# Edge-logits stage: edge-attribute loads, one-hot timing, and the early/late split of the source gathers

A Trainium2 kernel in raw Bass, reviewed for correctness before it was run.

## The reference

~~~python
import numpy as np
import jax
import jax.numpy as jnp
def _softmax(x, axis=-1):
    return jax.nn.softmax(x, axis=axis)
def _gelu(x):
    return jax.nn.gelu(x, approximate=True)
def _silu(x):
    return jax.nn.silu(x)
def _sigmoid(x):
    return jax.nn.sigmoid(x)
def _layernorm(x, axis=-1, eps=1e-05):
    m = jnp.mean(x, axis=axis, keepdims=True)
    v = jnp.var(x, axis=axis, keepdims=True)
    return (x - m) / jnp.sqrt(v + eps)
def _scatter_add(tgt, idx, src, axis=0):
    return tgt.at[idx].add(src)
def _segment_sum(src, seg, n):
    return jax.ops.segment_sum(src, seg, n)
kernel_name = 'mk_gps_d1_gnn_r8_19e832'
def setup_inputs(seed: int=0):
    np.random.seed(seed)
    _w = jnp.asarray
    def _rec_inputs():
        import jax
        import jax.numpy as jnp
        _gk = jax.random.key(seed)
        x = -0.0003713 + 1 * jax.random.normal(jax.random.fold_in(_gk, 1), (6250, 256), jnp.float32)
        src = jax.random.randint(jax.random.fold_in(_gk, 2), (100000,), 0, 6250, jnp.int32)
        dst = jnp.minimum((6250 * jax.random.uniform(jax.random.fold_in(_gk, 3), (100000,)) ** 2.0).astype(jnp.int32), 49999)
        _o = jnp.argsort(dst, stable=True)
        src = src[_o]
        dst = dst[_o]
        edge_attr_3 = -1.09012e-05 + 0.99985 * jax.random.normal(jax.random.fold_in(_gk, 11), (100000, 3), jnp.float32)
        return (x, src, dst, edge_attr_3)
    x, src, dst, edge_attr_3 = _rec_inputs()
    def _L0_gnn_setup():
        import jax, jax.numpy as jnp
        import numpy as np
        N = 6250
        E = 50000
        IN = 256
        H = 8
        D = 32
        EF = 3
        key = jax.random.key(seed)
        ks = jax.random.split(key, 8)
        x = jax.random.normal(ks[0], (N, IN), dtype=jnp.float32)
        edge_index = jax.random.randint(ks[1], (2, E), 0, N, dtype=jnp.int64)
        edge_attr = jax.random.normal(ks[2], (E, EF), dtype=jnp.float32)
        W = jax.random.normal(ks[3], (H * D, IN), dtype=jnp.float32) * np.float32(np.sqrt(2.0 / (IN + H * D)))
        a_src = jax.random.normal(ks[4], (H, D), dtype=jnp.float32) * np.float32(np.sqrt(2.0 / (H + D)))
        a_dst = jax.random.normal(ks[5], (H, D), dtype=jnp.float32) * np.float32(np.sqrt(2.0 / (H + D)))
        edge_W = jax.random.normal(ks[6], (H * D, EF), dtype=jnp.float32) * np.float32(np.sqrt(2.0 / (EF + H * D)))
        edge_b = jnp.zeros((H * D,), dtype=jnp.float32)
        bias = jnp.zeros((H * D,), dtype=jnp.float32)
        return {'x': x, 'W': W, 'a_src': a_src, 'a_dst': a_dst, 'edge_W': edge_W, 'edge_b': edge_b, 'bias': bias, 'edge_attr': edge_attr, 'edge_index': edge_index}
    _L0_gnn_all = _L0_gnn_setup()
    _L0_gnn_in = {k: v for k, v in _L0_gnn_all.items() if k in ('W', 'a_src', 'a_dst', 'edge_W', 'edge_b', 'bias')}
    del _L0_gnn_all
    def _L0_mix_setup():
        import jax, jax.numpy as jnp
        import numpy as np
        DIM = 256
        HEADS = 4
        DIM_HEAD = 32
        NUM_MEM = 4
        HIDDEN = HEADS * DIM_HEAD
        SCALE = DIM_HEAD ** (-0.5)
        def rmsnorm(x, g):
            n = jnp.linalg.norm(x, axis=-1, keepdims=True)
            return x / jnp.maximum(n, 1e-12) * g * x.shape[-1] ** 0.5
        key = jax.random.key(seed)
        ks = jax.random.split(key, 8)
        B, N = (4, 2048)
        return {'x': jax.random.normal(ks[0], (B, N, DIM), jnp.float32), 't': jax.random.normal(ks[1], (B,), jnp.float32), 'w_qkv': jax.random.normal(ks[2], (DIM, 3 * HIDDEN), jnp.float32) * 0.02, 'mem_kv': jax.random.normal(ks[3], (2, HEADS, DIM_HEAD, NUM_MEM), jnp.float32), 'w_out': jax.random.normal(ks[4], (HIDDEN, DIM), jnp.float32) * 0.02, 'b_out': jnp.zeros((DIM,), jnp.float32), 'g_out': jnp.ones((DIM,), jnp.float32), 'g_pre': jnp.ones((DIM,), jnp.float32)}
    _L0_mix_all = _L0_mix_setup()
    _L0_mix_in = {k: v for k, v in _L0_mix_all.items() if k in ('t', 'w_qkv', 'mem_kv', 'w_out', 'b_out', 'g_out', 'g_pre')}
    del _L0_mix_all
    def _L0_ffn_setup():
        import jax, jax.numpy as jnp
        import numpy as np
        B, S, D, H, E, K = (8, 1024, 256, 1024, 8, 2)
        key = jax.random.key(seed)
        ks = jax.random.split(key, 7)
        s_in = 1.0 / np.sqrt(D)
        s_hid = 1.0 / np.sqrt(H)
        return {'x': jax.random.normal(ks[0], (B, S, D), dtype=jnp.float32), 'Wg': jax.random.uniform(ks[1], (E, D), jnp.float32, -s_in, s_in), 'bg': jax.random.uniform(ks[2], (E,), jnp.float32, -s_in, s_in), 'W1': jax.random.uniform(ks[3], (E, H, D), jnp.float32, -s_in, s_in), 'b1': jax.random.uniform(ks[4], (E, H), jnp.float32, -s_in, s_in), 'W2': jax.random.uniform(ks[5], (E, D, H), jnp.float32, -s_hid, s_hid), 'b2': jax.random.uniform(ks[6], (E, D), jnp.float32, -s_hid, s_hid)}
    _L0_ffn_all = _L0_ffn_setup()
    _L0_ffn_in = {k: v for k, v in _L0_ffn_all.items() if k in ('Wg', 'bg', 'W1', 'b1', 'W2', 'b2')}
    del _L0_ffn_all
    return {'x': x, 'src': src, 'dst': dst, 'edge_attr_3': edge_attr_3, 'L0_gnn_W': _L0_gnn_in['W'], 'L0_gnn_a_src': _L0_gnn_in['a_src'], 'L0_gnn_a_dst': _L0_gnn_in['a_dst'], 'L0_gnn_edge_W': _L0_gnn_in['edge_W'], 'L0_gnn_edge_b': _L0_gnn_in['edge_b'], 'L0_gnn_bias': _L0_gnn_in['bias'], 'L0_mix_t': _L0_mix_in['t'], 'L0_mix_w_qkv': _L0_mix_in['w_qkv'], 'L0_mix_mem_kv': _L0_mix_in['mem_kv'], 'L0_mix_w_out': _L0_mix_in['w_out'], 'L0_mix_b_out': _L0_mix_in['b_out'], 'L0_mix_g_out': _L0_mix_in['g_out'], 'L0_mix_g_pre': _L0_mix_in['g_pre'], 'L0_ffn_Wg': _L0_ffn_in['Wg'], 'L0_ffn_bg': _L0_ffn_in['bg'], 'L0_ffn_W1': _L0_ffn_in['W1'], 'L0_ffn_b1': _L0_ffn_in['b1'], 'L0_ffn_W2': _L0_ffn_in['W2'], 'L0_ffn_b2': _L0_ffn_in['b2']}
def reference(x, src, dst, edge_attr_3, L0_gnn_W, L0_gnn_a_src, L0_gnn_a_dst, L0_gnn_edge_W, L0_gnn_edge_b, L0_gnn_bias, L0_mix_t, L0_mix_w_qkv, L0_mix_mem_kv, L0_mix_w_out, L0_mix_b_out, L0_mix_g_out, L0_mix_g_pre, L0_ffn_Wg, L0_ffn_bg, L0_ffn_W1, L0_ffn_b1, L0_ffn_W2, L0_ffn_b2):
    import jax
    import jax.numpy as jnp
    def _L0_gnn_ref(x, W, a_src, a_dst, edge_W, edge_b, bias, edge_attr, edge_index):
        import jax, jax.numpy as jnp
        import numpy as np
        N = 6250
        E = 50000
        IN = 256
        H = 8
        D = 32
        EF = 3
        n = x.shape[0]
        h = (x @ W.T).reshape(n, H, D)
        src, dst = (edge_index[0], edge_index[1])
        h_src = h[src]
        h_dst = h[dst]
        alpha = jnp.einsum('ehd,hd->eh', h_src, a_src) + jnp.einsum('ehd,hd->eh', h_dst, a_dst)
        enc = jax.nn.relu(edge_attr @ edge_W.T + edge_b).reshape(-1, H, D)
        alpha = alpha + jnp.sum(enc * h_dst, axis=-1)
        alpha = jnp.where(alpha >= 0, alpha, 0.2 * alpha)
        amax = jax.ops.segment_max(alpha, dst, num_segments=n)
        ex = jnp.exp(alpha - amax[dst])
        denom = jax.ops.segment_sum(ex, dst, num_segments=n)
        attn = ex / jnp.maximum(denom[dst], 1e-10)
        out = jax.ops.segment_sum(h_src * attn[..., None], dst, num_segments=n)
        return out.reshape(n, H * D) + bias
    def _L0_mix_ref(x, t, w_qkv, mem_kv, w_out, b_out, g_out, g_pre):
        import jax, jax.numpy as jnp
        import numpy as np
        DIM = 256
        HEADS = 4
        DIM_HEAD = 32
        NUM_MEM = 4
        HIDDEN = HEADS * DIM_HEAD
        SCALE = DIM_HEAD ** (-0.5)
        def rmsnorm(x, g):
            n = jnp.linalg.norm(x, axis=-1, keepdims=True)
            return x / jnp.maximum(n, 1e-12) * g * x.shape[-1] ** 0.5
        b, n, c = x.shape
        xn = rmsnorm(x, g_pre)
        qkv = xn @ w_qkv
        q, k, v = jnp.split(qkv, 3, axis=-1)
        def to_heads(z):
            return z.reshape(b, n, HEADS, DIM_HEAD).transpose(0, 2, 3, 1)
        q, k, v = map(to_heads, (q, k, v))
        mk = jnp.broadcast_to(mem_kv[0], (b, HEADS, DIM_HEAD, NUM_MEM))
        mv = jnp.broadcast_to(mem_kv[1], (b, HEADS, DIM_HEAD, NUM_MEM))
        k = jnp.concatenate([mk, k], axis=-1)
        v = jnp.concatenate([mv, v], axis=-1)
        q = jax.nn.softmax(q, axis=-2) * SCALE
        k = jax.nn.softmax(k, axis=-1)
        context = jnp.einsum('bhdn,bhen->bhde', k, v)
        out = jnp.einsum('bhde,bhdn->bhen', context, q)
        out = out.transpose(0, 3, 1, 2).reshape(b, n, HIDDEN)
        out = rmsnorm(out @ w_out + b_out, g_out)
        return out + x
    def _L0_ffn_ref(x, Wg, bg, W1, b1, W2, b2):
        import jax, jax.numpy as jnp
        import numpy as np
        B, S, D, H, E, K = (8, 1024, 256, 1024, 8, 2)
        gate_scores = jnp.einsum('bsd,ed->bse', x, Wg) + bg
        topk_scores, topk_idx = jax.lax.top_k(gate_scores, K)
        topk_probs = jax.nn.softmax(topk_scores, axis=-1)
        combine = jnp.sum(topk_probs[..., None] * jax.nn.one_hot(topk_idx, E, dtype=x.dtype), axis=-2)
        out = jnp.zeros_like(x)
        for e in range(E):
            h = jax.nn.relu(jnp.einsum('bsd,hd->bsh', x, W1[e]) + b1[e])
            y = jnp.einsum('bsh,dh->bsd', h, W2[e]) + b2[e]
            out = out + combine[..., e:e + 1] * y
        return out
    edge_index = jnp.stack([src, dst])
    xn = _layernorm(x, axis=-1)
    x = x + _L0_gnn_ref(xn, L0_gnn_W, L0_gnn_a_src, L0_gnn_a_dst, L0_gnn_edge_W, L0_gnn_edge_b, L0_gnn_bias, edge_attr_3, edge_index) + _L0_mix_ref(xn[None], L0_mix_t, L0_mix_w_qkv, L0_mix_mem_kv, L0_mix_w_out, L0_mix_b_out, L0_mix_g_out, L0_mix_g_pre)[0]
    x = x + _L0_ffn_ref(_layernorm(x, axis=-1)[None], L0_ffn_Wg, L0_ffn_bg, L0_ffn_W1, L0_ffn_b1, L0_ffn_W2, L0_ffn_b2)[0]
    return x
_drawn_inputs = setup_inputs
def setup_inputs(seed=0):
    import zlib
    import numpy as np
    out = dict(_drawn_inputs(seed))
    spreads = {'L0_gnn_edge_b': (0.0, 0.1),
     'L0_gnn_bias': (0.0, 0.1),
     'L0_mix_b_out': (0.0, 0.1),
     'L0_mix_g_out': (1.0, 0.2),
     'L0_mix_g_pre': (1.0, 0.6)}
    factors = {'L0_mix_w_qkv': 8.0,
     'L0_mix_mem_kv': 8.0,
     'L0_mix_w_out': 8.0,
     'L0_ffn_bg': 3.627,
     'L0_ffn_b1': 8.0,
     'L0_ffn_b2': 8.0}
    for name, (base, spread) in spreads.items():
        noise = np.random.default_rng([zlib.crc32(name.encode()), seed]).standard_normal(out[name].shape)
        drawn = base * np.exp(spread * noise) if base else spread * noise
        out[name] = jnp.asarray(drawn.astype(out[name].dtype))
    for name, factor in factors.items():
        out[name] = (out[name] * factor).astype(out[name].dtype)
    return out
~~~

## The kernel before

This version passed the check below.

Parts that the change does not touch are left out, as marked.

~~~python
from contextlib import ExitStack
import concourse.bass as bass
from concourse import mybir
F32 = mybir.dt.float32
BF16 = mybir.dt.bfloat16
I32 = mybir.dt.int32
U32 = mybir.dt.uint32
ALU = mybir.AluOpType
ACT = mybir.ActivationFunctionType
AX = mybir.AxisListType
P = 128
N, C = 6250, 256
E = 100000
H, D = 8, 32
HW = D + 1
ROW = H * HW
NT = -(-N // P)
NPAD = NT * P
NLAST = N - (NT - 1) * P
ETILES = -(-E // P)
ER = 7
EP = 112
EROWS = EP * ER
EFULL = E // (ER * P)
EREST = E - EFULL * ER * P
CH = 16
CT = -(-(ETILES + NT - 1) // CH)
V = CH * CT
VC = -(-V // P)
VPAD = VC * P
NOWHERE = 7000
BIG = 1e30
EPS = 1e-5
MH, MD, MEM = 4, 32, 4
MHID = MH * MD
QW = 3 * MHID
NE = 8
HID = 1024
BROWS = NE * (HID + C) // P
NB = (2 * NPAD + NE * (P - 1)) // P + 1
NW = C + 2 * H
BS = 8
NBLK = V // BS
SLOTS = 4
EARLY = 24
G = 7
R = 8
assert NBLK % SLOTS == 0 and EARLY % SLOTS == 0 and (NBLK + SLOTS) * BS <= VPAD
assert NT % G == 0 and NT % R == 1 and V % BS == 0 and ETILES + NT - 1 <= V and ETILES < EROWS
class Ctx:
    pass
def allocators(nc, ctx):
    def sb(name, shape, dt=F32):
        return ctx.enter_context(nc.sbuf_tensor(name, shape, dt))
    def ps(name, shape, dt=F32):
        return ctx.enter_context(nc.psum_tensor(name, shape, dt))
    used = []
    def sem(name):
        used.append(nc.alloc_semaphore(name))
        return used[-1]
    def give_back():
        if used:
            nc.clear_and_free_semaphores(used)
            nc.all_engine_barrier()
    ctx.callback(give_back)
    return sb, ps, sem
def chain(eng, sem):
    count = [0]
    def link(ins):
        count[0] += 1
        ins.then_inc(sem, 1)
        eng.wait_ge(sem, count[0])
    return link
def node_tiles(eng, k, j):
    words = [eng.value_load(k.nt_words[0:1, bass.ds(j * (BS // 4) + w, 1)]) for w in range(BS // 4)]
    return [((words[b // 4] >> (6 * (b % 4))) & 63).with_bounds(min_val=0, max_val=NT - 1) for b in range(BS)]
def heads(ap, width=D):
    return ap.rearrange("p (h d) -> p h d", d=width)
def moments(nc, link, stats, mv, ready):
    even, odd = stats[:, :, 1], stats[:, :, 4]
    link(nc.vector.tensor_tensor(mv[:, :, 0], even, odd, ALU.subtract))
    link(nc.vector.tensor_scalar(mv[:, :, 0], mv[:, :, 0], 0.5, None, ALU.mult))
    link(nc.vector.tensor_tensor(mv[:, :, 1], mv[:, :, 0], mv[:, :, 0], ALU.mult))
    link(nc.vector.tensor_tensor(mv[:, :, 0], stats[:, :, 2], stats[:, :, 5], ALU.add))
    link(nc.vector.scalar_tensor_tensor(mv[:, :, 1], mv[:, :, 0], 1.0 / C, mv[:, :, 1], ALU.mult, ALU.add))
    link(nc.vector.tensor_tensor(mv[:, :, 0], even, odd, ALU.add))
    nc.vector.tensor_scalar(mv[:, :, 0], mv[:, :, 0], 0.5, None, ALU.mult).then_inc(ready, 1)
def edge_tables(nc, k):
    with ExitStack() as ctx:
        sb, ps, sem = allocators(nc, ctx)
        dst_in = sb("dst_in", [EP, ER * P], I32)
        src_in = sb("src_in", [EP, ER * P], I32)
        ea_in = sb("ea_in", [EP, ER * P * 3])
        iota_i = sb("iota_i", [P, VPAD], I32)
        nt_row = sb("nt_row", [1, VPAD], I32)
        words_f = sb("words_f", [1, VPAD // 4])
        iota_v = sb("iota_v", [P, VPAD])
        iota_e = sb("iota_e", [P, ER])
        iota_s = sb("iota_s", [P, VC])
        last_tile = sb("last_tile", [EP, ER], I32)
        ends_at = sb("ends_at", [EP, ER])
        passed = sb("passed", [EP, VPAD])
        passed_b = sb("passed_b", [EP, VPAD], BF16)
        ones_b = sb("ones_b", [P, 1], BF16)
        et_raw = sb("et_raw", [P, VC])
        et_f = sb("et_f", [P, VC])
        et_u = sb("et_u", [P, VC], U32)
        nt_f = sb("nt_f", [P, VC])
        nt_i = sb("nt_i", [P, VC], I32)
        nt_base = sb("nt_base", [P, VC])
        dst_g = sb("dst_g", [P, VC, P], I32)
        src_g = sb("src_g", [P, VC, P], I32)
        ea_g = sb("ea_g", [P, VC, P * 3])
        local = sb("local", [P, VC, P])
        local_c = sb("local_c", [P, VC, P])
        local_b = sb("local_b", [P, VC, P], BF16)
        key = sb("key", [P, VC, P])
        src_f = sb("src_f", [P, VC, P])
        ea_rest = sb("ea_rest", [P, VC, 3, P])
        ea_parts = sb("ea_parts", [P, VC, 3, 3, P], BF16)
        ew_t = sb("ew_t", [3, C])
        ew_33 = sb("ew_33", [3, ROW])
        ew_rest = sb("ew_rest", [3, ROW])
        ew_parts = sb("ew_parts", [3, 3, ROW], BF16)
        eb_in = sb("eb_in", [1, C])
        eb_33 = sb("eb_33", [1, ROW])
        eb_rest = sb("eb_rest", [1, ROW])
        eb_parts = sb("eb_parts", [1, 3, ROW], BF16)
        ps_et = ps("ps_et", [P, 512])
        ps_local = ps("ps_local", [P, 2, 512])
        ps_src = ps("ps_src", [P, 2, 512])
        padded, edges_in, edge_w_in = sem("padded"), sem("edges_in"), sem("edge_w_in")
        tables_out, iotas = sem("tables_out"), sem("iotas")
        passed_ready, et_counted, et_ready = sem("passed_ready"), sem("et_counted"), sem("et_ready")
        gathered = [sem(f"gathered{i}") for i in range(3)]
        dve_step, pool_step = sem("et_dve_step"), sem("et_pool_step")
        nt_out, row_in, locals_ready, parts_ready = sem("nt_out"), sem("row_in"), sem("locals_ready"), sem("parts_ready")
        turned, cols_ready, vt_out, w_split, w_out, w_rows = (
            sem("turned"), sem("cols_ready"), sem("vt_out"), sem("w_split"), sem("w_out"), sem("w_rows"))
        block = ctx.enter_context(nc.Block())
        @block.sync
        def _(sp):
            with nc.allow_non_contiguous_dma("a small weight and a short list are read across"):
# ... lines 144 to 147 left out
                for buf, src, w in ((dst_in, k.dst, 1), (src_in, k.src, 1),
                                    (ea_in, k.edge_attr.rearrange("e f -> (e f)"), 3)):
                    sp.dma_start(buf[0:EFULL, :], src[0:full * w].rearrange("(p n) -> p n", p=EFULL)).then_inc(edges_in, 16)
                    sp.dma_start(buf[EFULL:EFULL + 1, 0:EREST * w],
                                 src[full * w:E * w].rearrange("(a n) -> a n", a=1)).then_inc(edges_in, 16)
                sp.wait_ge(edges_in, 96)
                for buf, out in ((dst_in, k.dst_rows), (src_in, k.src_rows), (ea_in, k.ea_rows)):
                    sp.dma_start(out.rearrange("(p r) e -> p (r e)", r=ER), buf[:, :]).then_inc(tables_out, 16)
                sp.wait_ge(w_split, 2)
# ... lines 157 to 159 left out
                for j in range(3):
                    for f in range(3):
                        r = 9 * j + 3 * f
                        sp.dma_start(k.enc_w[r:r + 3, :], k.ew_rows[j, f:f + 1, :].to_broadcast([3, ROW])).then_inc(w_rows, 16)
                sp.dma_start(k.enc_w[27:30, :], k.eb_rows[:, :]).then_inc(w_rows, 16)
                sp.wait_ge(et_ready, 1)
# ... lines 166 to 172 left out
                for c in range(VC):
                    sp.dma_start(k.ea_parts[:, c * P:(c + 1) * P, :].rearrange("r v e -> v r e"),
                                 ea_parts[:, c].rearrange("p f i e -> p (f i) e")).then_inc(vt_out, 16)
                sp.wait_ge(w_rows, 160)
                sp.wait_ge(row_in, 16)
                sp.wait_ge(vt_out, 16 * (2 + VC))
        @block.gpsimd
        def _(pool):
            link = chain(pool, pool_step)
            nc.gpsimd.memset(dst_in[:, :], NOWHERE).then_inc(padded, 1)
            nc.gpsimd.memset(src_in[:, :], 0).then_inc(padded, 1)
            nc.gpsimd.memset(ea_in[:, :], 0.0).then_inc(padded, 1)
            nc.gpsimd.memset(ones_b[:, :], 1.0).then_inc(iotas, 1)
            link(nc.gpsimd.iota(iota_i[:, :], [[1, VPAD]], 0, 0))
# ... lines 187 to 201 left out
        def _(dve):
# ... lines 203 to 247 left out
            ea_v = ea_g[:, :, :].rearrange("p c (e f) -> p c f e", f=3)
            link(nc.vector.tensor_copy(ea_parts[:, :, :, 0, :], ea_v))
            link(nc.vector.tensor_tensor(ea_rest[:, :, :, :], ea_v, ea_parts[:, :, :, 0, :], ALU.subtract))
            link(nc.vector.tensor_copy(ea_parts[:, :, :, 1, :], ea_rest[:, :, :, :]))
            nc.vector.tensor_tensor(ea_parts[:, :, :, 2, :], ea_rest[:, :, :, :], ea_parts[:, :, :, 1, :],
                                    ALU.subtract).then_inc(parts_ready, 1)
            dve.wait_ge(row_in, 16)
# ... lines 255 to 482 left out
                    pe.wait_ge(w_node_ready, 1)
                for b in range(2):
                    last = nc.tensor.transpose(ps_w[:, b * P:(b + 1) * P], w_nat[:, b, a * P:(a + 1) * P], k.ident[:, :])
                last.then_inc(w_turned, 1)
            pe.wait_ge(blocks_ready, 1)
            pe.wait_ge(w_node_ready, 2)
            for a in range(2):
                for b in range(2):
                    last = nc.tensor.matmul(ps_w[:, C + 2 * H * a:C + 2 * H * (a + 1)], w_nat[:, b, a * P:(a + 1) * P],
                                            a_blocks[:, b, :], start=b == 0, stop=b == 1)
            last.then_inc(a_folded, 1)
            pe.wait_ge(w_node_ready, 4)
            pe.wait_ge(dve_step, 2)
            def turn_rows(t, g):
                pe.wait_ge(xn_ready, t + 1)
                pe.wait_ge(xt_ready, t + 1)
                for a in range(2):
                    last = nc.tensor.transpose(ps_t[g % 2][:, a * P:(a + 1) * P], xn[:, g % 4, a * P:(a + 1) * P], k.ident[:, :])
                last.then_inc(x_turned, 1)
            def products(t, s):
                pe.wait_ge(xt_ready, t + 3)
                pe.wait_ge(ps_h_free, t + 1)
                for a in range(2):
                    last = nc.tensor.matmul(ps_h[s][:, 0:NW], xn_t[:, s, a, :], w_node[:, a, :], start=a == 0, stop=a == 1)
                last.then_inc(h_done, 1)
                pe.wait_ge(ps_q_free, t + 1)
                for a in range(2):
                    last = nc.tensor.matmul(ps_q[s][:, 0:QW], xn_t[:, s, a, :], w_qkv[:, a, :], start=a == 0, stop=a == 1)
                last.then_inc(q_done, 1)
            turn_rows(0, 0)
            with pe.Fori(0, NT // R) as it:
                for g in range(R):
                    turn_rows(it * R + (g + 1), g + 1)
                    products(it * R + g, g % 2)
            products(NT - 1, 0)
class SourceGathers:
    def __init__(self, nc, k, sb, sem, tag, first, last):
        self.nc, self.k, self.first, self.turns = nc, k, first, (last - first) // SLOTS
        self.idx = [sb(f"src_idx_{tag}{s}", [P, BS], U32) for s in range(SLOTS)]
        self.ring = [sb(f"src_ring_{tag}{s}", [P, BS, H]) for s in range(SLOTS)]
        self.gathered = [sem(f"src_gathered_{tag}{s}") for s in range(SLOTS)]
        self.seen, self.idx_ready, self.taken = sem(f"src_seen_{tag}"), sem(f"src_idx_ready_{tag}"), sem(f"src_taken_{tag}")
    def take(self, pool, turn, s):
        pool.wait_ge(self.gathered[s], (turn + 1) * (16 * BS))
        pool.sem_inc(self.seen, 1)
        cols = bass.ds((turn * SLOTS + (self.first + s)) * BS, BS)
        self.nc.gpsimd.tensor_copy(self.k.src_all[:, cols, :], self.ring[s][:, :, :]).then_inc(self.taken, 1)
    def gather(self, pool, turn, s):
        cols = bass.ds((turn * SLOTS + (self.first + s)) * BS, BS)
        self.nc.gpsimd.tensor_copy(self.idx[s][:, :], self.k.src_col[:, cols]).then_inc(self.idx_ready, 1)
        pool.wait_ge(self.idx_ready, turn * SLOTS + (s + 1))
        pool.sem_inc(self.seen, 1)
        for b in range(BS):
            pool.indirect_dma_start(self.ring[s][:, b, :], None, self.k.src_logits[:, :],
                                    bass.IndirectOffsetOnAxis(ap=self.idx[s][:, b:b + 1], axis=0)).then_inc(self.gathered[s], 16)
    def run(self, pool):
        for s in range(SLOTS):
            self.gather(pool, 0, s)
        with pool.Fori(1, self.turns) as it:
            for s in range(SLOTS):
                self.take(pool, it - 1, s)
                pool.wait_ge(self.taken, (it - 1) * SLOTS + (s + 1))
                self.gather(pool, it, s)
        for s in range(SLOTS):
            self.take(pool, self.turns - 1, s)
def edge_logits(nc, k):
    with ExitStack() as ctx:
        sb, ps, sem = allocators(nc, ctx)
        hd_tab = sb("hd_tab", [P, NT, 3 * ROW], BF16)
        ea_t = [sb(f"ea_t{s}", [30, BS * P], BF16) for s in range(2)]
        loc_row = [sb(f"loc_row{s}", [P, BS * P], BF16) for s in range(2)]
        onehot = [sb(f"onehot{s}", [P, BS * P], BF16) for s in range(2)]
        enc = sb("enc", [P, 4, ROW])
        prod = sb("prod", [P, 4, ROW])
        outside = sb("outside", [P, V])
        outside2 = sb("outside2", [P, V])
        ps_enc = [ps(f"ps_enc{i}", [P, 512]) for i in range(4)]
        ps_hd = [ps(f"ps_hd{i}", [P, 512]) for i in range(4)]
        tab_in, set_up = sem("tab_in"), sem("set_up")
        ea_in = [sem(f"ea_in{s}") for s in range(2)]
        loc_in = [sem(f"loc_in{s}") for s in range(2)]
        sources = SourceGathers(nc, k, sb, sem, "late", EARLY, NBLK)
        enc_done, relu_done, hd_done = sem("enc_done"), sem("relu_done"), sem("hd_done")
        prod_done, reduced, onehot_ready = sem("prod_done"), sem("reduced"), sem("onehot_ready")
        out_step, sp_seen = sem("b_out_step"), sem("sp_seen")
        block = ctx.enter_context(nc.Block())
        @block.sync
        def _(sp):
            for t in range(0, NT, G):
                sp.dma_start(hd_tab[:, t:t + G, :], k.hd_parts[t * P:(t + G) * P, :].rearrange("(t p) c -> p t c", p=P)).then_inc(tab_in, 16)
            sp.wait_ge(set_up, 2)
            def bring(j, s):
                sp.wait_ge(onehot_ready, j + 1)
                sp.sem_inc(sp_seen, 1)
                sp.wait_ge(hd_done, (j + 1) * BS)
                for i in range(3):
                    sp.dma_start(ea_t[s][9 * i:9 * i + 9, :],
                                 k.ea_parts[:, bass.ds(j * BS, BS), :].rearrange("r v e -> r (v e)")).then_inc(ea_in[s], 16)
                sp.dma_start(loc_row[s][:, :], k.local_rows[bass.ds(j * BS, BS), :].rearrange("(a v) e -> a (v e)", a=1)
                             .to_broadcast([P, BS * P])).then_inc(loc_in[s], 16)
            with sp.Fori(0, NBLK // 2) as it:
                for s in range(2):
                    bring(it * 2 + s, s)
            bring(NBLK, 0)
            sp.wait_ge(ea_in[0], 48 * (NBLK // 2 + 1))
            sp.wait_ge(loc_in[0], 16 * (NBLK // 2 + 1))
        @block.gpsimd
        def _(pool):
            for s in range(2):
                nc.gpsimd.memset(ea_t[s][:, :], 1.0).then_inc(set_up, 1)
            sources.run(pool)
        @block.scalar
        def _(act):
            act.sem_inc(hd_done, 2 * BS)
            act.sem_inc(onehot_ready, 2)
            act.sem_inc(relu_done, 4)
            act.sem_inc(prod_done, 4)
            act.sem_inc(reduced, 4)
            with act.Fori(0, NBLK // 2) as it:
                for s in range(2):
                    j = it * 2 + s
                    for b in range(BS):
                        v = j * BS + b
                        act.wait_ge(enc_done, v + 1)
                        act.wait_ge(prod_done, v + 1)
                        nc.scalar.activation(enc[:, b % 4, :], ps_enc[b % 4][:, 0:ROW], ACT.Relu).then_inc(relu_done, 1)
        @block.tensor
        def _(pe):
            def encode(v, s, b):
                if b % 2 == 0:
                    pe.wait_ge(relu_done, v + 2)
                nc.tensor.matmul(ps_enc[b % 4][:, 0:ROW], ea_t[s][:, b * P:(b + 1) * P], k.enc_w[:, :],
                                 start=True, stop=True).then_inc(enc_done, 1)
            def turn(it, last):
                tiles = [node_tiles(pe, k, it * 2), None]
                for s in range(2):
                    j = it * 2 + s
                    for b in range(BS):
                        v = j * BS + b
                        if b < BS - 1:
                            encode(v + 1, s, b + 1)
                        elif s == 0 or not last:
                            pe.wait_ge(ea_in[1 - s], (it + (1 + s)) * 48)
                            encode(v + 1, 1 - s, 0)
                        if s == 0 and b == 4:
                            tiles[1] = node_tiles(pe, k, j + 1)
                        if b == 0:
                            pe.wait_ge(onehot_ready, j + 3)
                        if b % 2 == 0:
                            pe.wait_ge(prod_done, v + 2)
                        for i in range(3):
                            mm = nc.tensor.matmul(ps_hd[b % 4][:, 0:ROW], onehot[s][:, b * P:(b + 1) * P],
                                                  hd_tab[:, bass.ds(tiles[s][b], 1), i * ROW:(i + 1) * ROW], start=i == 0, stop=i == 2)
                        mm.then_inc(hd_done, 1)
            pe.wait_ge(tab_in, 16 * (NT // G))
            pe.wait_ge(ea_in[0], 48)
            pe.wait_ge(relu_done, 4)
            encode(0, 0, 0)
            with pe.Fori(0, NBLK // 2 - 1) as it:
                turn(it, False)
            turn(NBLK // 2 - 1, True)
        @block.vector
        def _(dve):
            link = chain(dve, out_step)
            def one_hot(s):
                nc.vector.tensor_scalar(onehot[s][:, :], loc_row[s][:, :], k.iota_col[:, 0:1], None, ALU.is_equal).then_inc(onehot_ready, 1)
            def multiply(v, b):
                dve.wait_ge(hd_done, v + (2 * BS + 1))
                dve.wait_ge(relu_done, v + 5)
                dve.wait_ge(reduced, v + 1)
                nc.vector.tensor_tensor(prod[:, b % 4, :], enc[:, b % 4, :], ps_hd[b % 4][:, 0:ROW], ALU.mult).then_inc(prod_done, 1)
            def turn(it, last):
                for s in range(2):
                    j = it * 2 + s
                    for b in range(BS):
                        v = j * BS + b
                        if b == BS - 2:
                            dve.wait_ge(loc_in[1 - s], (it + (1 + s)) * 16)
                            dve.wait_ge(hd_done, (j + 2) * BS)
                            one_hot(1 - s)
                        if not last or s == 0 or b < BS - 1:
                            multiply(v + 1, b + 1)
                        dve.wait_ge(prod_done, v + 5)
                        nc.vector.tensor_reduce(k.alpha[:, bass.ds(v, 1), :], heads(prod[:, b % 4, :], HW), AX.X, ALU.add).then_inc(reduced, 1)
            dve.wait_ge(loc_in[0], 16)
            one_hot(0)
            multiply(0, 0)
            with dve.Fori(0, NBLK // 2 - 1) as it:
                turn(it, False)
            turn(NBLK // 2 - 1, True)
            dve.wait_ge(sources.taken, NBLK - EARLY)
            dve.wait_ge(reduced, V + 4)
            link(nc.vector.tensor_tensor(k.alpha[:, :, :], k.alpha[:, :, :], k.src_all[:, :, :], ALU.add))
            link(nc.vector.tensor_scalar(k.src_all[:, :, :], k.alpha[:, :, :], 0.2, None, ALU.mult))
            link(nc.vector.tensor_tensor(k.alpha[:, :, :], k.alpha[:, :, :], k.src_all[:, :, :], ALU.max))
            link(nc.vector.tensor_scalar(outside[:, :], k.local_col[:, 0:V], 0.0, -BIG, ALU.is_lt, ALU.mult))
            link(nc.vector.tensor_scalar(outside2[:, :], k.local_col[:, 0:V], float(P), -BIG, ALU.is_ge, ALU.mult))
            link(nc.vector.tensor_tensor(outside[:, :], outside[:, :], outside2[:, :], ALU.add))
            link(nc.vector.tensor_tensor(k.alpha[:, :, :], k.alpha[:, :, :], outside[:, :].unsqueeze(2).to_broadcast([P, V, H]), ALU.add))
def segment_softmax(nc, k):
    with ExitStack() as ctx:
        sb, ps, sem = allocators(nc, ctx)
        L = CT * P
        gathered_cols = [sb(f"turn_in{s}", [P, 2, P]) for s in range(2)]
        alpha_t = sb("alpha_t", [P, L])
        key_t = sb("key_t", [P, L])
        reset = sb("reset", [P, L + 1])
        fwd = sb("fwd", [P, L])
        best = sb("best", [P, L])
        edge_stat = sb("edge_stat", [P, 4])
        stat_all = sb("stat_all", [P, CH, 4])
        other = sb("other", [P, 2, 2, CH])
        across = sb("across", [P, 2])
        zeros = sb("zero_rows", [P, 2, C])
        zeroed, cleared = sem("zero_rows_set"), sem("cleared")
        ps_in = [ps(f"ps_in{s}", [P, 512]) for s in range(2)]
        ps_out = [ps(f"ps_out{s}", [P, 512]) for s in range(2)]
        keys_in, stat_ready, stat_out, stat_in = sem("keys_in"), sem("stat_ready"), sem("stat_out"), sem("stat_in")
        cols_ready, cols_turned, cols_copied = sem("s_cols_ready"), sem("s_cols_turned"), sem("s_cols_copied")
        shifted, exp_ready, exp_turned, exp_copied = sem("shifted"), sem("exp_ready"), sem("exp_turned"), sem("exp_copied")
        dve_step = sem("s_dve_step")
        block = ctx.enter_context(nc.Block())
        by_chunk = k.alpha[:, :, :].rearrange("p (j g) h -> p g j h", g=CT)
        @block.sync
        def _(sp):
            for j in range(CH):
                sp.dma_start(key_t[H * j:H * (j + 1), :], k.key_rows[j * CT:(j + 1) * CT, :].rearrange("(a v) e -> a (v e)", a=1)
                             .to_broadcast([H, L])).then_inc(keys_in, 16)
            sp.wait_ge(stat_ready, 4)
            sp.dma_start(k.chunk_stats[:, :], edge_stat[:, :]).then_inc(stat_out, 16)
            sp.wait_ge(stat_out, 16)
            for j in range(CH):
                sp.dma_start(stat_all[H * j:H * (j + 1), :, :], k.chunk_stats.rearrange("(i h) c -> h i c", h=H)).then_inc(stat_in, 16)
            sp.wait_ge(zeroed, 1)
            for b in range(0, NB, 2):
                sp.dma_start(k.list_rows[b * P:(b + 2) * P, :].rearrange("(t p) c -> p t c", p=P), zeros[:, :, :]).then_inc(cleared, 16)
            sp.wait_ge(cleared, 8 * NB)
        @block.gpsimd
        def _(pool):
            nc.gpsimd.memset(zeros[:, :, :], 0.0).then_inc(zeroed, 1)
        @block.scalar
        def _(act):
            act.sem_inc(cols_turned, 2)
            act.sem_inc(cols_copied, 2)
            with act.Fori(0, CT // 4) as it:
                for s in range(2):
                    act.wait_ge(cols_turned, it * 2 + (s + 1))
                    nc.scalar.copy(gathered_cols[s][:, :, :].rearrange("p g (j h) -> p g j h", h=H),
                                   by_chunk[:, bass.ds(it * 4 + 2 * s, 2), :, :]).then_inc(cols_ready, 1)
            act.wait_ge(shifted, 1)
            with act.Fori(0, CT // 4) as it:
                for s in range(2):
                    act.wait_ge(exp_turned, it * 2 + (s + 1))
                    nc.scalar.activation(gathered_cols[s][:, :, :].rearrange("p g e -> p (g e)"),
                                         alpha_t[:, bass.ds((it * 4 + 2 * s) * P, 2 * P)], ACT.Exp).then_inc(exp_ready, 1)
        @block.tensor
        def _(pe):
            with pe.Fori(0, CT // 4) as it:
                for s in range(2):
                    pe.wait_ge(cols_ready, it * 2 + (s + 1))
                    pe.wait_ge(cols_copied, it * 2 + (s + 1))
                    for g in range(2):
                        last = nc.tensor.transpose(ps_in[s][:, g * P:(g + 1) * P], gathered_cols[s][:, g, :], k.ident[:, :])
                    last.then_inc(cols_turned, 1)
            with pe.Fori(0, CT // 4) as it:
                for s in range(2):
                    pe.wait_ge(exp_ready, it * 2 + (s + 1))
                    pe.wait_ge(exp_copied, it * 2 + (s + 1))
                    for g in range(2):
                        last = nc.tensor.transpose(ps_out[s][:, g * P:(g + 1) * P], gathered_cols[s][:, g, :], k.ident[:, :])
                    last.then_inc(exp_turned, 1)
        @block.vector
# ... lines 755 to 790 left out
def aggregate(nc, k):
    with ExitStack() as ctx:
# ... lines 793 to 805 left out
        def _(sp):
            def bring(turn, s):
                sp.dma_start(src_idx[s][:, :], k.src_col[:, bass.ds((turn * SLOTS + s) * BS, BS)]).then_inc(idx_in[s], 16)
            for s in range(SLOTS):
                bring(0, s)
            with sp.Fori(0, NBLK // SLOTS) as it:
                for s in range(SLOTS):
                    sp.wait_ge(rows_in[s], (it + 1) * (16 * BS))
                    bring(it + 1, s)
            for s in range(SLOTS):
                sp.wait_ge(idx_in[s], 16 * (NBLK // SLOTS + 1))
        @block.gpsimd
        def _(pool):
            with pool.Fori(0, NBLK // SLOTS) as it:
                for s in range(SLOTS):
                    pool.wait_ge(idx_in[s], (it + 1) * 16)
# ... lines 822 to 827 left out
        def _(act):
            with act.Fori(0, NBLK // 2) as it:
                for s in range(2):
                    for b in range(BS):
# ... lines 832 to 838 left out
        def _(pe):
            with pe.Fori(0, NBLK // 2) as it:
                for s in range(2):
                    for b in range(BS):
# ... lines 843 to 849 left out
        def _(dve):
# ... lines 851 to 853 left out
            def weigh(v, s, b):
                dve.wait_ge(summed, v + 1)
                nc.vector.tensor_tensor(heads(weighted[:, b % 4, :], HW), heads(rows[s][:, b, :], HW),
                                        k.alpha[:, bass.ds(v, 1), :].rearrange("p a h -> p h a").to_broadcast([P, H, HW]),
                                        ALU.mult).then_inc(weighted_ready, 1)
            def turn(it, last):
# ... lines 860 to 877 left out
            weigh(1, 0, 1)
            with dve.Fori(0, NBLK // SLOTS - 1) as it:
                turn(it, False)
            turn(NBLK // SLOTS - 1, True)
def linear_attention(nc, k):
    with ExitStack() as ctx:
# ... lines 884 to 926 left out
        roots, scale_ready, xn_ready, base_step, base_ready = (
            sem("roots"), sem("m_scale_ready"), sem("m_xn_ready"), sem("base_step"), sem("base_ready"))
        sources = SourceGathers(nc, k, sb, sem, "early", 0, EARLY)
        base_out = [sem(f"base_out{g}") for g in range(G)]
        dve_step, pool_step = sem("m_dve_step"), sem("m_pool_step")
# ... lines 932 to 936 left out
        def _(sp):
            sp.dma_start(mem_k[:, :], k.mem_kv[0].rearrange("h d m -> (h d) m")).then_inc(small_in, 16)
            sp.dma_start(mem_v[:, :], k.mem_kv[1].rearrange("h d m -> (h d) m")).then_inc(small_in, 16)
            sp.dma_start(w_out[:, :], k.w_out[:, :]).then_inc(small_in, 16)
            sp.dma_start(b_out[:, :], k.b_out.rearrange("(a c) -> a c", a=1).to_broadcast([P, C])).then_inc(small_in, 16)
            sp.dma_start(g_out[:, :], k.g_out.rearrange("(a c) -> a c", a=1).to_broadcast([P, C])).then_inc(small_in, 16)
            sp.dma_start(bias[:, :], k.bias.rearrange("(a c) -> a c", a=1).to_broadcast([P, C])).then_inc(small_in, 16)
            with sp.Fori(0, NT // G) as it:
                for g in range(G):
# ... lines 946 to 961 left out
        def _(dve):
            link = chain(dve, dve_step)
            link(nc.vector.tensor_reduce(q_max[:, :], q_heads, AX.X, ALU.max))
            nc.vector.tensor_tensor(q_heads, q_heads, q_max[:, :].rearrange("p (t h) -> p t h", h=MH).unsqueeze(3)
                                    .to_broadcast([P, NT, MH, MD]), ALU.subtract).then_inc(q_shifted, 1)
            link(nc.vector.tensor_scalar(beyond[:, :], k.iota_col[:, :], float(NLAST), -BIG, ALU.is_ge, ALU.mult))
            link(nc.vector.tensor_scalar(keys[:, NT - 1, :], keys[:, NT - 1, :], beyond[:, 0:1], None, ALU.add))
# ... lines 969 to 978 left out
            link(nc.vector.tensor_copy(k_top_row[:, :], ps_b[:, 0:P]))
            nc.vector.tensor_tensor(keys, keys, k_top_row[:, :].unsqueeze(1).to_broadcast([P, NT, P]), ALU.subtract).then_inc(k_shifted, 1)
            dve.wait_ge(q_exp, 1)
            link(nc.vector.tensor_reduce(q_sum[:, :], q_heads, AX.X, ALU.add))
# ... lines 983 to 996 left out
            def normed_q(t, g):
                dve.wait_ge(qn_turned, t + 1)
                nc.vector.tensor_tensor(q_norm[:, g % 4, :].rearrange("p (a h d) -> p a h d", a=1, d=MD), q_heads[:, bass.ds(t, 1)],
                                        q_sum[:, bass.ds(t * MH, MH)].rearrange("p (a h) -> p a h", a=1).unsqueeze(3)
                                        .to_broadcast([P, 1, MH, MD]), ALU.mult).then_inc(qn_ready, 1)
            def taken_out(t, s):
                dve.wait_ge(out_done, t + 1)
# ... lines 1004 to 1110 left out
def gate(nc, k):
    with ExitStack() as ctx:
# ... lines 1113 to 1183 left out
        def _(dve):
            link = chain(dve, dve_step)
            link(nc.vector.tensor_scalar(den[:, :], sums[:, :, D], 1e-10, None, ALU.max))
            link(nc.vector.reciprocal(den[:, :], den[:, :]))
            link(nc.vector.tensor_tensor(sums[:, :, 0:D], sums[:, :, 0:D], den[:, :].unsqueeze(2).to_broadcast([P, NT * H, D]), ALU.mult))
            dve.wait_ge(base_in, 16 * (NT // G))
            x1_heads = x1[:, :, :].rearrange("p t (h d) -> p (t h) d", d=D)
# ... lines 1191 to 1216 left out
            def across(ap):
                return ap.unsqueeze(2).to_broadcast([P, NT, NE])
            for n, (s, hot) in enumerate(((score, first), (score2, second))):
                link(nc.vector.tensor_reduce(top[:, n, :], s[:, :, :], AX.X, ALU.max))
# ... lines 1221 to 1245 left out
            link(nc.vector.tensor_tensor(upto[:, :, :], upto[:, :, :], totals[:, :, :], ALU.subtract))
            link(nc.vector.tensor_tensor(upto[:, :, :], upto[:, :, :], starts[:, :].unsqueeze(1).to_broadcast([P, NT, NE]), ALU.add))
            link(nc.vector.tensor_tensor(upto[:, :, :], upto[:, :, :], ps_before[:, 0:NT * NE].rearrange("p (t e) -> p t e", e=NE), ALU.add))
            for n, hot in enumerate((first, second)):
                link(nc.vector.tensor_tensor(place[:, :, :], upto[:, :, :], hot[:, :, :], ALU.mult))
                link(nc.vector.tensor_reduce(place_f[:, n, :], place[:, :, :], AX.X, ALU.add))
            link(nc.vector.tensor_copy(k.places[:, :, :], place_f[:, :, :]))
            link(nc.vector.tensor_tensor(block_no[:, :, :], block_no[:, :, :], ends[:, :].unsqueeze(1).to_broadcast([P, NB, NE]), ALU.is_ge))
            link(nc.vector.tensor_reduce(expert_f[:, :], block_no[:, :, :], AX.X, ALU.add))
            link(nc.vector.tensor_scalar(expert_f[:, :], expert_f[:, :], float(NE - 1), None, ALU.min))
# ... lines 1256 to 1637 left out
def program(nc, k):
    with ExitStack() as ctx:
        sb, ps, sem = allocators(nc, ctx)
        dram = lambda name, shape, dt=F32: nc.dram_tensor(name, shape, dt, kind="Internal").ap()
# ... lines 1642 to 1646 left out
        k.key_rows = dram("key_rows", [VPAD, P])
        k.ea_parts = dram("ea_part_rows", [9, VPAD, P], BF16)
        k.ew_rows = dram("ew_rows", [3, 3, ROW], BF16)
        k.eb_rows = dram("eb_rows", [3, ROW], BF16)
# ... lines 1651 to 1672 left out
        with ExitStack() as edges:
            k.local_col = edges.enter_context(nc.sbuf_tensor("local_col", [P, VPAD], F32))
            k.src_col = edges.enter_context(nc.sbuf_tensor("src_col", [P, VPAD], U32))
            edge_tables(nc, k)
            k.src_all = edges.enter_context(nc.sbuf_tensor("src_all", [P, V, H], F32))
            with ExitStack() as nodes:
                k.rstd = nodes.enter_context(nc.sbuf_tensor("rstd", [P, NT], F32))
                k.shift = nodes.enter_context(nc.sbuf_tensor("shift", [P, NT], F32))
                k.norm = nodes.enter_context(nc.sbuf_tensor("norm", [P, NT], F32))
                k.x_res = nodes.enter_context(nc.sbuf_tensor("x_res", [P, NT, C], F32))
                k.qkv = nodes.enter_context(nc.sbuf_tensor("qkv", [P, NT, QW + 1], F32))
                node_rows(nc, k)
                linear_attention(nc, k)
            k.alpha = edges.enter_context(nc.sbuf_tensor("alpha", [P, V, H], F32))
            edge_logits(nc, k)
            segment_softmax(nc, k)
            k.acc = edges.enter_context(nc.sbuf_tensor("acc", [P, NT, ROW], F32))
# ... lines 1690 to 1697 left out
_NAMES = {"x": "x", "src": "src", "dst": "dst", "edge_attr_3": "edge_attr", "L0_gnn_W": "W", "L0_gnn_a_src": "a_src",
# ... lines 1699 to 1702 left out
def kernel(**inputs):
# ... lines 1704 to 1708 left out
    for name, short in _NAMES.items():
        a = np.ascontiguousarray(inputs[name])
        arrays["in_" + short] = a
        k.__dict__[short] = nc.dram_tensor("in_" + short, a.shape, mybir.dt.from_np(a.dtype), kind="ExternalInput").ap()
    k.out = nc.dram_tensor("out", (N, C), F32, kind="ExternalOutput").ap()
# ... lines 1714 to 1717 left out
~~~

## The change

The three loads that put copies of the nine edge-attribute part rows into partitions 0 to 26 of `ea_t` become one load whose source repeats with a zero step, so SP issues fewer DMAs per block and `ea_in` rises by 16 per block. The vector engine builds the next block's one-hot halfway through the current block, which gives the tensor engine that operand earlier. `EARLY` drops from 24 to 20, which moves four blocks of source-logit gathers out of the attention stage and into the edge-logits stage.

~~~diff
--- before.py
+++ after.py
@@ -41,9 +41,9 @@
 NW = C + 2 * H
 BS = 8
 NBLK = V // BS
 SLOTS = 4
-EARLY = 24
+EARLY = 20
 G = 7
 R = 8
 assert NBLK % SLOTS == 0 and EARLY % SLOTS == 0 and (NBLK + SLOTS) * BS <= VPAD
 assert NT % G == 0 and NT % R == 1 and V % BS == 0 and ETILES + NT - 1 <= V and ETILES < EROWS
@@ -574,18 +574,17 @@
             def bring(j, s):
                 sp.wait_ge(onehot_ready, j + 1)
                 sp.sem_inc(sp_seen, 1)
                 sp.wait_ge(hd_done, (j + 1) * BS)
-                for i in range(3):
-                    sp.dma_start(ea_t[s][9 * i:9 * i + 9, :],
-                                 k.ea_parts[:, bass.ds(j * BS, BS), :].rearrange("r v e -> r (v e)")).then_inc(ea_in[s], 16)
+                sp.dma_start(ea_t[s][0:27, :],
+                             k.ea_parts[:, bass.ds(j * BS, BS), :].rearrange("r v e -> r (v e)").unsqueeze(0).to_broadcast([3, 9, BS * P])).then_inc(ea_in[s], 16)
                 sp.dma_start(loc_row[s][:, :], k.local_rows[bass.ds(j * BS, BS), :].rearrange("(a v) e -> a (v e)", a=1)
                              .to_broadcast([P, BS * P])).then_inc(loc_in[s], 16)
             with sp.Fori(0, NBLK // 2) as it:
                 for s in range(2):
                     bring(it * 2 + s, s)
             bring(NBLK, 0)
-            sp.wait_ge(ea_in[0], 48 * (NBLK // 2 + 1))
+            sp.wait_ge(ea_in[0], 16 * (NBLK // 2 + 1))
             sp.wait_ge(loc_in[0], 16 * (NBLK // 2 + 1))
         @block.gpsimd
         def _(pool):
             for s in range(2):
@@ -621,9 +620,9 @@
                         v = j * BS + b
                         if b < BS - 1:
                             encode(v + 1, s, b + 1)
                         elif s == 0 or not last:
-                            pe.wait_ge(ea_in[1 - s], (it + (1 + s)) * 48)
+                            pe.wait_ge(ea_in[1 - s], (it + (1 + s)) * 16)
                             encode(v + 1, 1 - s, 0)
                         if s == 0 and b == 4:
                             tiles[1] = node_tiles(pe, k, j + 1)
                         if b == 0:
@@ -634,9 +633,9 @@
                             mm = nc.tensor.matmul(ps_hd[b % 4][:, 0:ROW], onehot[s][:, b * P:(b + 1) * P],
                                                   hd_tab[:, bass.ds(tiles[s][b], 1), i * ROW:(i + 1) * ROW], start=i == 0, stop=i == 2)
                         mm.then_inc(hd_done, 1)
             pe.wait_ge(tab_in, 16 * (NT // G))
-            pe.wait_ge(ea_in[0], 48)
+            pe.wait_ge(ea_in[0], 16)
             pe.wait_ge(relu_done, 4)
             encode(0, 0, 0)
             with pe.Fori(0, NBLK // 2 - 1) as it:
                 turn(it, False)
@@ -655,9 +654,9 @@
                 for s in range(2):
                     j = it * 2 + s
                     for b in range(BS):
                         v = j * BS + b
-                        if b == BS - 2:
+                        if b == BS // 2:
                             dve.wait_ge(loc_in[1 - s], (it + (1 + s)) * 16)
                             dve.wait_ge(hd_done, (j + 2) * BS)
                             one_hot(1 - s)
                         if not last or s == 0 or b < BS - 1:
~~~

## The check

The check is the build for the chip, then a run in the instruction-level simulator with its race detector on. The run must end, and the outputs must be finite and agree with the reference within bounds. The ways it can end:

A. it passes
B. a data race: two accesses to the same memory (SBUF, PSUM or DRAM) that nothing orders, a PSUM bank conflict among them
C. a semaphore race: a wait that different increments can meet, or an increment or clear that is not ordered with a wait and can change what the wait sees
D. deadlock or hang: instructions wait on each other for ever, whether the build finds the cycle, the simulator stops, or the run times out
E. NaN or inf turns up in an output or on the way
F. wrong values: finite, but they differ from the reference by more than the check allows
G. a read of memory that was never written or still holds another tile's data, or an access out of bounds
H. the build refuses the kernel: no space, an operand or instruction that the hardware rules do not allow, or a check of the builder such as low-precision accumulation
I. the chip stops the program with an error

## The review, before the run

The constants come out as ETILES = 782, NT = 49, CT = 52, V = 832, VPAD = 896 and NBLK = 104. The edge loop therefore has 52 trips of two blocks.

**Merged load, contents.** The destination `ea_t[s][0:27, :]` is [27, 1024] and the source is `to_broadcast([3, 9, BS * P])`. Both hold 27648 bf16 elements. Read in order, source (i, r, n) lands in row 9i + r, exactly as the old loop had it. Rows 27 to 29 keep the 1.0 from the Pool memset, which SP waits for with `sp.wait_ge(set_up, 2)`. The repeat is on the source, which the Trainium skill's DMA page allows; no destination element is named twice. The destination steps partitions only in dim 0, so the rule against later dims that step partitions is kept. There is no cast, so an SP queue may carry the transfer.

**Merged load, acceptance.** This place deserves the least trust. The two sides have different ranks, and every other plain `dma_start` shown has equal shapes. If the builder demands equal shapes, it refuses this line. If it matched the two sides by splitting the destination's 27 partitions into 3 by 9, the result would be the forbidden form. The same skill page takes each side's slowest dim separately when it chooses the engine count (here 3 and 27, so three engines) and reports DMAs whose sides were split differently. Equal element counts therefore look sufficient. A leading repeat of 3 limits the spread over engines, which costs speed only.

**`ea_in` counts.** Each block adds 16.
- PE first waits for 16.
- It then waits for `(it + (1 + s)) * 16`. For s = 0 that is load it + 1 on `ea_in[1]`, and for s = 1 load it + 2 on `ea_in[0]`.
- SP ends on 16 * 53 on `ea_in[0]`, which is 52 loop loads plus `bring(NBLK, 0)`.
- No 48 remains.

Two loads on one semaphore are never in flight together. `bring(j + 2, s)` needs block j's `hd_done`, and PE reaches that only after its wait for block j's load.

**`ea_t` reuse.** `hd_done` starts at 16, so `sp.wait_ge(hd_done, (j + 1) * BS)` means blocks up to j − 2 are finished. PE issues `encode(v + 1, ...)` before tile v's gather matmuls, so the encodes that read the old `ea_t[s]` are finished too.

**One-hot at b = 4.** `dve.wait_ge(hd_done, (j + 2) * BS)` means 8j real completions, so block j − 1 no longer reads `onehot[1 - s]`. The multiply already issued for tile 8j + 4 waited for a higher count, so the move loses no protection. `loc_row[1 - s]` is guarded by `loc_in[1 - s]`, and its next load waits for `onehot_ready`. `multiply` and the reduce keep their own waits.

**Deadlock.** The wait at b = 4 needs `bring(j + 1)`. That needs j real one-hots and 8j tiles, and both exist before DVE gets there. For j = 0, ACT's seeds of 2 and 16 let `bring(1, 1)` through. In the last turn at s = 1, DVE waits for 53 * 16 on `loc_in[0]`. `bring(104, 0)` supplies the last 16 after block 102, and PE can finish that block without the new one-hot.

**Seeded semaphores.** The first DVE increment of `onehot_ready` needs `loc_in[0]`. That load waits for ACT's seed, so the order of the increments is unchanged.

**Source gathers.** The early run covers blocks 0 to 19 in 5 turns, and the late run covers 20 to 103 in 21 turns. `take` writes columns from `self.first`, so `src_all` is filled without gap or overlap. The late `taken` total is 84, equal to `NBLK - EARLY`. The assertion on `EARLY % SLOTS` holds. Ring slots and index reuse do not depend on the split.

**Bounds.** The extra block reads `ea_parts` and `local_rows` 832 to 839, below 896, as before.

**Numerics and space.** Operands, values and order of sums are unchanged. No buffer, bank or semaphore is added.

Chances: A 77%, B 3%, C 2%, D 2%, E 1%, F 3%, G 2%, H 9%, I 1%.

Forecast: A

## The result

The version passed the check.

## An earlier try

An earlier version of this change was refused by the build:

~~~text
AssertionError: Cannot rearrange SBTensorHandle or PSumTensorHandle across different partitions
  line 1686, in program: edge_logits(nc, k)
  line 569, in edge_logits: @block.sync
  line 584, in _: bring(it * 2 + s, s)
  line 578, in bring: sp.dma_start(ea_t[s][0:27, :].rearrange("(i r) e -> i r e", i=3),
~~~

From that version to this one:

~~~diff
--- before.py
+++ after.py
@@ -569,19 +569,19 @@
         @block.sync
         def _(sp):
             for t in range(0, NT, G):
                 sp.dma_start(hd_tab[:, t:t + G, :], k.hd_parts[t * P:(t + G) * P, :].rearrange("(t p) c -> p t c", p=P)).then_inc(tab_in, 16)
             sp.wait_ge(set_up, 2)
             def bring(j, s):
                 sp.wait_ge(onehot_ready, j + 1)
                 sp.sem_inc(sp_seen, 1)
                 sp.wait_ge(hd_done, (j + 1) * BS)
-                sp.dma_start(ea_t[s][0:27, :].rearrange("(i r) e -> i r e", i=3),
+                sp.dma_start(ea_t[s][0:27, :],
                              k.ea_parts[:, bass.ds(j * BS, BS), :].rearrange("r v e -> r (v e)").unsqueeze(0).to_broadcast([3, 9, BS * P])).then_inc(ea_in[s], 16)
                 sp.dma_start(loc_row[s][:, :], k.local_rows[bass.ds(j * BS, BS), :].rearrange("(a v) e -> a (v e)", a=1)
                              .to_broadcast([P, BS * P])).then_inc(loc_in[s], 16)
             with sp.Fori(0, NBLK // 2) as it:
                 for s in range(2):
                     bring(it * 2 + s, s)
             bring(NBLK, 0)
             sp.wait_ge(ea_in[0], 16 * (NBLK // 2 + 1))
             sp.wait_ge(loc_in[0], 16 * (NBLK // 2 + 1))
~~~

## Which parts matter

Each of these was run through the same check:

- the change without its part at lines 578 to 580 (from `for i in range(3):`) of the kernel before: failed with a semaphore race ("SemaphoreRace: PE (I-3598) waits for semaphore $102 ea_in0 >= 16, which can be met by SP (I-3110) (incremented it to 16) and also by SP (I-3112) (incremented it to 48): on hardware the wait may pass after either.")
- the change without its part at lines 587 to 587 (from `sp.wait_ge(ea_in[0], 48 * (NBLK // 2 + 1))`) of the kernel before: deadlocked ("DeadlockException: Deadlock detected! / simulate(): machine quiescent with 5 timeline(s) still parked — deadlock: /   core 0 I-3133: parked on SemWait { wait: SyncWait { sync_type: semaphore, id: 102, ant_name: Some("ea_in0"), wait_mode: sem_ge_imm, wait_value: Some(2544), wait_reg: None }, receive_overhead_ns: 0 }")
- the change without its part at lines 625 to 625 (from `pe.wait_ge(ea_in[1 - s], (it + (1 + s)) * 48)`) of the kernel before: deadlocked ("DeadlockException: Deadlock detected! / simulate(): machine quiescent with 5 timeline(s) still parked — deadlock: /   core 0 I-10027: parked on SemWait { wait: SyncWait { sync_type: semaphore, id: 115, ant_name: Some("hd_done"), wait_mode: sem_ge_reg, wait_value: None, wait_reg: Some("SP_tmp_3101") }, receive_overhead_ns: 0 }")

## Why

The riskiest place was the merged load. Its destination is `ea_t[s][0:27, :]`, of shape [27, 1024], and its source is `.unsqueeze(0).to_broadcast([3, 9, BS * P])`, of shape [3, 9, 1024]. Both hold 27648 elements, and the passing run shows that the builder takes sides of different rank here. The earlier try regrouped the SBUF side with `.rearrange("(i r) e -> i r e", i=3)` and was refused: "Cannot rearrange SBTensorHandle or PSumTensorHandle across different partitions". The fix left the destination flat and kept the grouping in the DRAM source.

The order of the source dims keeps the numbers right. With the copy index outermost, copy i of part row r lands in row 9i + r. `enc_w` is built with `r = 9 * j + 3 * f`, so each copy meets its own weight part. A repeat placed inside, [9, 3, ...], would put the rows at 3r + i and pair them wrongly (not run).

The counts on `ea_in` had to change together with the load, and three runs decide this.

- **Three loads kept, waits lowered to 16.** This failed with a semaphore race: PE's wait for `ea_in0 >= 16` "can be met by SP (I-3110) (incremented it to 16) and also by SP (I-3112) (incremented it to 48)". With one load per block, 16 means that all 27 rows have landed.
- **SP's last wait kept at `48 * (NBLK // 2 + 1)`.** On SP, the 52 loop loads on slot 0 and `bring(NBLK, 0)` come first in the code, and the wait follows them. They bring `ea_in[0]` to 16 * 53 = 848. The wait asks for 2544, the value in the message, and nothing after it increments the semaphore.
- **PE's wait in `turn` kept at `* 48`.** On PE, in trip 0 with s = 0 and b = 7, the wait on `ea_in[1]` stands before the gather matmuls of tile 7. SP has passed `bring(0, 0)` and `bring(1, 1)`, so `ea_in[1]` is 16. Its next call, `bring(2, 0)`, waits for `hd_done` 24, while seed plus finished tiles give 16 + 7 = 23. SP waits for PE's tile 7, and PE waits for SP's later loads. The message shows a wait on `hd_done` whose value register is `SP_tmp_3101`, which fits this count.

The remaining 48, in `pe.wait_ge(ea_in[0], 48)` before the loop, would block in the same way, because the second slot-0 load needs eight finished tiles (not run).

Reuse of `ea_t[s]` rests on `sp.wait_ge(hd_done, (j + 1) * BS)`. After the seed of 16 this means that blocks up to j − 2 are done, and PE issues each encode before the gather that raises `hd_done`. The same line lets `bring(j + 2, s)` start only once block j is done, so neither `ea_in` semaphore ever counts two loads in flight.

The one-hot at `b == BS // 2` overwrites `onehot[1 - s]`, which block j − 1 read. `dve.wait_ge(hd_done, (j + 2) * BS)` asks for 8j finished tiles, and the multiply for tile 8j + 4, issued just before, already needed 8j + 5. The load it needs, `bring(j + 1)`, asks for j one-hots and 8j tiles, both of which exist by then. Without the `loc_in` wait, DVE could build the one-hot from the old block's rows (not run).

`EARLY = 20` gives 5 early turns and 21 late ones. Late `taken` reaches 84, which equals `NBLK - EARLY`. A value that is not a multiple of 4 stops at the assertion on `EARLY % SLOTS` (not run).

The evidence does not isolate the `EARLY` part or the one-hot part; they rest on the counts above and on the pass as a whole. No timing is shown, so whether the change is faster is open.

## On a chip

The pass leaves open how the chip runs this 3-D source into a 27-partition SBUF destination, and at what speed. By the Trainium skill's "DMA: Bandwidth & Descriptors" page, slowest dims of 3 and 27, if the instruction carries them as written, put the load on three engines, and each load raises `ea_in` by 13 at once, without waiting for data; the code waits for the full 16 with one load in flight per semaphore. The exact shape pair is covered by nothing shown.

## The review in hindsight

The forecast was right. The deciding step was the work on `ea_in`: it counted 52 loop loads plus `bring(NBLK, 0)`, checked that "No 48 remains", and showed that two loads on one semaphore are never in flight together. The three runs with a part left out fail exactly where those counts would have been off.

It also named the correct weak place, the acceptance of unequal ranks, and called a split of the destination's 27 partitions "the forbidden form". The earlier try was refused for just such a split, written out in the code.

There is one real flaw in how that suspicion was closed. The step "Equal element counts therefore look sufficient" leaned on the skill page's rule for the engine count and on its account of DMAs whose sides were split differently. That account covers transfers from DRAM to DRAM, not an SBUF destination, and both describe what the hardware does rather than what the builder accepts. No line of the kernel settled it, since every other plain `dma_start` printed has equal shapes. Only the build answered it, so the 9% on H was a fair price for an open point.

## What to carry to other kernels

When several DMAs on one semaphore become one that adds only 16, change every wait on that semaphore in the same edit: here an old multiple left in either of two waits deadlocked, and lowered waits over the old DMAs were a semaphore race. To fill several partition groups of an SBUF tile with copies, one form that the builder and the simulator took keeps the SBUF side flat and puts the repeat in the DRAM source; the builder refused a rearrange that split the partition dim. How a chip runs that form is not shown, so check it there. Then check that the repeat is in the dim that matches the row order the consumer expects.
